# A change to a kernel

A Trainium2 kernel in raw Bass. Each change is traced through the code before it is run; then its result is given, and at the end why.

## The inputs

From the reference program:

~~~python
kernel_name = 'mk_adaln_attn_ffn_d1_seqx_r8_47c608'
~~~

The reference program's inputs, by name, type and shape:

~~~text
x: float32 [64, 32, 512]
itok_Bx16_0_63: int32 [64, 16]
itok_B_207_1644: int32 [64]
itok_B_0_30: int32 [64]
L0_cond_Wq: float32 [4096, 512]
L0_cond_Wk: float32 [1024, 512]
L0_cond_Wv: float32 [1024, 512]
L0_cond_Wo: float32 [512, 4096]
L0_cond_q_norm_w: float32 [128]
L0_cond_k_norm_w: float32 [128]
L0_cond_k_cache: float32 [64, 32, 8, 128]
L0_cond_v_cache: float32 [64, 32, 8, 128]
L0_attn_w_qkv: float32 [6144, 512]
L0_attn_w_dense: float32 [512, 4096]
L0_cond2_weights: float32 [32, 32, 32]
L0_ffn_W_base: float32 [512, 512]
L0_ffn_b_base: float32 [512]
L0_ffn_W_gate: float32 [8, 512]
L0_ffn_A: float32 [8, 16, 512]
L0_ffn_B: float32 [8, 512, 16]
~~~

## The kernel

This version passes the check below. Parts that the changes do not touch are left out, as marked.

~~~python
import math
from contextlib import ExitStack
import numpy as np
import concourse.bass as bass
from concourse import mybir
F32 = mybir.dt.float32
F32R = mybir.dt.float32r
BF16 = mybir.dt.bfloat16
I32 = mybir.dt.int32
ACT = mybir.ActivationFunctionType
ALU = mybir.AluOpType
AX = mybir.AxisListType
B, S, HID = 64, 32, 512
TOK = B * S
P = 128
D, HQ, HK = 128, 32, 8
G = HQ // HK
PAGES, PSIZE, NPP = 64, 32, 16
L = PSIZE * NPP
KC = HID // P
TILES = TOK // P
SEQ = P // S
NT = 4
SPAN = TOK // NT
BS = B // NT
# ... lines 26 to 28 left out
EPS = 1e-6
SCALE = 1.0 / math.sqrt(D)
OUT_OF_REACH = -1e30
HALF = D // 2
GS = G * S
def split_product(pe, out, a_hi, a_lo, b_hi, b_lo, start, stop):
    pe.matmul(out, a_hi, b_hi, start=start, stop=False)
# ... lines 36 to 114 stand in the diff
            for s in range(SEQ):
                r = slice(s * S, (s + 1) * S)
                sp.dma_start(len_i[r, :], a["lens_t"][s:s + 1, :].to_broadcast([S, TILES])).then_inc(const_loaded, 16)
                sp.dma_start(c["subj"][r, :], a["subj_t"][s:s + 1, :].to_broadcast([S, TILES])).then_inc(const_loaded, 16)
# ... lines 119 to 169 stand in the diff
                pool.iota(c["tok_i"][s * S:(s + 1) * S, :], pattern=[[0, 1]], base=0, channel_multiplier=1).then_inc(ident_step, 1)
            pool.wait_ge(ident_step, SEQ + 1)
            pool.iota(key_i[:, :], pattern=[[1, L]], base=0, channel_multiplier=0).then_inc(ident_step, 1)
# ... lines 173 to 245 stand in the diff
            def step(m):
# ... lines 247 to 272 stand in the diff
                                   freq.rearrange("p (o f) -> p o f", o=1).to_broadcast([P, TILES, HALF]), ALU.mult))
            magic = 1.5 * 2.0 ** 23
            step(dve.tensor_scalar(turns, angle, 1.0 / (2 * math.pi), magic, ALU.mult, ALU.add))
# ... lines 276 to 278 left out
            c3 = 2 * math.pi - c1 - c2
            for part in (c1, c2, c3):
# ... lines 281 to 286 stand in the diff
            for tab, row in ((tab_q, wq_row), (tab_k, wk_row)):
                for half in range(2):
                    cols = slice(half * HALF, (half + 1) * HALF)
                    other = slice((1 - half) * HALF, (2 - half) * HALF)
                    def w(part):
                        return row[:, part].rearrange("p (o f) -> p o f", o=1).to_broadcast([P, TILES, HALF])
# ... lines 293 to 304 stand in the diff
                dve.tensor_tensor(nw[:, 2, :], nw[:, 1, :], nw[:, 1, :], ALU.mult).then_inc(dve_step, 1)
                dve.wait_ge(dve_step, m + 3)
                dve.tensor_tensor(nw[:, 2, :], nw[:, 2, :], nw[:, 0, :], ALU.mult).then_inc(dve_step, 1)
                dve.wait_ge(dve_step, m + 4)
                dve.tensor_scalar(nw[:, 2, :], nw[:, 2, :], -0.5, 1.5, ALU.mult, ALU.add).then_inc(dve_step, 1)
# ... lines 310 to 360 stand in the diff
                        w = slice(k * 512, (k + 1) * 512)
# ... lines 362 to 397 stand in the diff
        N2 = 2 * HK
        Q = 4
        KEYS = L + S
        LOW = 224
        MASKS, ROWS = 4, 8
        LAST = B // 2 - 1
        k_pool = c["k_pool"][:, :].rearrange("p (a n) -> p a n", a=PAGES)
# ... lines 405 to 408 left out
        reach = hold(nc.sbuf_tensor("reach", [P, 2, KEYS], BF16))
        masked = hold(nc.sbuf_tensor("masked", [P, MASKS, KEYS], F32))
        probs = hold(nc.sbuf_tensor("probs", [P, ROWS, KEYS], F32))
        weights_t = hold(nc.sbuf_tensor("weights_t", [P, 2, L], F32))
# ... lines 413 to 418 stand in the diff
        rows_now = hold(nc.sbuf_tensor("rows_now", [P, 2, 4], I32))
        ps_scores = hold(nc.psum_tensor("ps_scores", [P, 2, 1024], F32))
# ... lines 421 to 423 left out
        pool_loaded = c["pool_loaded"]
# ... lines 425 to 431 left out
        exp_done = hold(nc.semaphore("exp_done"))
# ... lines 433 to 443 left out
        reach_done = hold(nc.semaphore("reach_done"))
# ... lines 445 to 483 left out
        def _(pool):
            def gather_v(b, slot):
                pool.tensor_copy(rows_now[:, slot, :], c["vrow"][:, bass.ds(b * 4, 4)]).then_inc(rows_ready, 1)
# ... lines 487 to 492 left out
            def gather_k(b, slot):
                for half in range(2):
                    first = half * NPP // 2
                    page = nc.values_load_multi_w_load_instructions(
                        c["table"][0:1, bass.ds(b * NPP + first, NPP // 2)], engines=(mybir.EngineType.Pool,), min_val=0, max_val=PAGES - 1,
                        skip_runtime_bounds_check_because="the reference's indices lie in the pool")[1]
                    for k in range(NPP // 2):
# ... lines 500 to 506 stand in the diff
            with pool.Fori(0, LAST) as i:
                for j in range(2):
                    b = i * 2 + j
                    pool.wait_ge(scores_done, b * HK + HK)
                    pool.sem_inc(pool_passed)
                    gather_k(b + 2, j)
                    pool.wait_ge(pv_done, b * HK + HK)
# ... lines 514 to 516 left out
        def _(act):
# ... lines 518 to 541 left out
            copy_o(2 * B - 1, 1, B - 1)
        @block.vector
        def _(dve):
# ... lines 545 to 555 stand in the diff
                dve.reciprocal(inv[:, k % ROWS:k % ROWS + 1], total[:, k % ROWS:k % ROWS + 1]).then_inc(inv_done, 1)
                dve.wait_ge(inv_done, n + 1)
                dve.tensor_scalar(probs[:, k % ROWS, 0:L], probs[:, k % ROWS, 0:L], inv[:, k % ROWS:k % ROWS + 1], None, ALU.mult).then_inc(w_done, 1)
# ... lines 559 to 587 left out
        def _(pe):
            pe.sem_inc(own_pv_done, 1)
            def scores(n, k, b):
                h, j = k % HK, (k // HK) % 2
                if h == 0:
                    pe.wait_ge(qk_loaded[j], (b - j) * 16 + 32)
                    pe.wait_ge(k_gathered, b + 1)
                if not isinstance(n, int) or n >= 2:
                    pe.wait_ge(shift_done, n - 1)
                keys = slice(h * PSIZE, (h + 1) * PSIZE)
                pe.matmul(ps_scores[:, k % 2, LOW:512], q_t[:, j, h, :], k_all[:, j, 0:9, keys], start=True, stop=True)
                pe.matmul(ps_scores[:, k % 2, 512:LOW + KEYS], q_t[:, j, h, :], k_all[:, j, 9:NPP + 1, keys],
                          start=True, stop=True).then_inc(scores_done, 1)
# ... lines 601 to 608 left out
            def pair_of(i, first, last):
                for k in range(N2):
# ... lines 611 to 615 left out
                    m.then_inc(turns_done, 1)
# ... lines 617 to 627 stand in the diff
                        pe.wait_ge(o_copied, i * Q + g + 1)
# ... lines 629 to 640 left out
        hold = opened.enter_context
        w_raw = hold(nc.sbuf_tensor(f"{name}_w_raw", [P, 2, G, HID], F32))
        w_hi = hold(nc.sbuf_tensor(f"{name}_w_hi", [P, 2, G, HID], F32R))
        w_lo = hold(nc.sbuf_tensor(f"{name}_w_lo", [P, 2, G, HID], F32R))
# ... lines 645 to 648 left out
        w_loaded = [hold(nc.semaphore(f"{name}_w_loaded{k}")) for k in range(2)]
        h_loaded = [hold(nc.semaphore(f"{name}_h_loaded{k}")) for k in range(2)]
        w_hi_done = hold(nc.semaphore(f"{name}_w_hi_done"))
        w_lo_done = hold(nc.semaphore(f"{name}_w_lo_done"))
# ... lines 653 to 657 left out
        UN = 2 * NT
# ... lines 659 to 763 left out
        hold = opened.enter_context
        BANKS = 6
        w_raw = hold(nc.sbuf_tensor("yv_w_raw", [P, KC, HK * D], F32))
        w_hi = hold(nc.sbuf_tensor("yv_w_hi", [P, KC, HK * D], F32R))
        w_lo = hold(nc.sbuf_tensor("yv_w_lo", [P, KC, HK * D], F32R))
        rows = hold(nc.sbuf_tensor("yv_rows", [P, 3, HK * D], F32))
        ps_v = hold(nc.psum_tensor("yv_ps", [P, BANKS, 512], F32))
        w_loaded = [hold(nc.semaphore(f"yv_w_loaded{k}")) for k in range(2)]
        w_hi_done = hold(nc.semaphore("yv_w_hi_done"))
        w_lo_done = hold(nc.semaphore("yv_w_lo_done"))
# ... lines 774 to 845 left out
        hold = opened.enter_context
        WC = 5 * D
        w_hi = hold(nc.sbuf_tensor("s4_w_hi", [P, 2, KC, WC], F32R))
        w_lo = hold(nc.sbuf_tensor("s4_w_lo", [P, 2, KC, WC], F32R))
# ... lines 850 to 852 left out
        scores = hold(nc.sbuf_tensor("s4_scores", [P, BS, S], F32))
# ... lines 854 to 860 left out
        ps_proj = hold(nc.psum_tensor("s4_ps_proj", [P, 2, 512], F32))
        ps_scores = hold(nc.psum_tensor("s4_ps_scores", [P, 4, GS], F32))
        ps_o = hold(nc.psum_tensor("s4_ps_o", [P, SEQ, 4, GS], F32))
        v_loaded = [hold(nc.semaphore(f"s4_v{k}_loaded")) for k in range(2)]
        w_hi_done = hold(nc.semaphore("s4_w_hi_done"))
        w_lo_done = hold(nc.semaphore("s4_w_lo_done"))
        proj_done = hold(nc.semaphore("s4_proj_done"))
        proj_free = hold(nc.semaphore("s4_proj_free"))
# ... lines 869 to 873 left out
        store_free = [hold(nc.semaphore(f"s4_store{k}_free")) for k in range(2)]
        block = hold(nc.Block())
        UN = 2 * NT
# ... lines 877 to 982 left out
            def project(n, k, grp, heads):
                w, span = (k // NT) % 2, k % NT
                if span == 0:
                    pe.wait_ge(w_lo_done, grp + 1)
                for r in heads:
                    pe.wait_ge(proj_free, n * PJ + r + 1)
                    for q in range(KC):
                        cols = slice(r * D, (r + 1) * D)
                        toks = slice(span * SPAN, (span + 1) * SPAN)
                        m = split_product(pe, ps_proj[:, (k * PJ + r) % 2, :], w_hi[:, w, q, cols], w_lo[:, w, q, cols],
                                          y_hi[:, q, toks], y_lo[:, q, toks], q == 0, q == KC - 1)
                    m.then_inc(proj_done, 1)
# ... lines 995 to 1028 left out
        hold = opened.enter_context
        y_t = hold(nc.sbuf_tensor("s6_y_t", [P, TILES, KC * P], F32))
        mix_bd, wb, wga, lb, bias, order_i = f["mix_bd"], f["wb"], f["wga"], f["lb"], f["bias"], f["order_i"]
# ... lines 1032 to 1079 left out
            def step(m):
                steps[0] += 1
                m.then_inc(step_done, 1)
                dve.wait_ge(step_done, steps[0])
# ... lines 1084 to 1158 left out
def build(nc, a, out, scratch):
    with ExitStack() as opened:
        hold = opened.enter_context
        ident = hold(nc.sbuf_tensor("ident", [P, P], F32))
        tok_i = hold(nc.sbuf_tensor("tok_i", [P, 1], I32))
        tok_f = hold(nc.sbuf_tensor("tok_f", [P, 1], F32))
        subj = hold(nc.sbuf_tensor("subj", [P, TILES], I32))
        table = hold(nc.sbuf_tensor("table", [1, B * NPP], I32))
        causal = hold(nc.sbuf_tensor("causal", [P, S], F32))
        own_seq = hold(nc.sbuf_tensor("own_seq", [P, SEQ], F32))
        c = dict(ident=ident, tok_i=tok_i, tok_f=tok_f, subj=subj, table=table, causal=causal, own_seq=own_seq)
        with ExitStack() as parts:
            keep = parts.enter_context
            c.update(k_pool=keep(nc.sbuf_tensor("k_pool", [P, PAGES * HK * PSIZE], F32)),
                     pool_loaded=keep(nc.semaphore("pool_loaded")),
# ... lines 1174 to 1180 stand in the diff
        y_cleared = hold(nc.semaphore("y_cleared"))
        x2 = y[:, :, :].rearrange("p k n -> p (k n)").rearrange("p (t n) -> p t n", n=HID)
        x_loaded = hold(nc.semaphore("x2_loaded"))
        with ExitStack() as parts:
            y_hi = parts.enter_context(nc.sbuf_tensor("y_hi", [P, KC, TOK], F32R))
            y_lo = parts.enter_context(nc.sbuf_tensor("y_lo", [P, KC, TOK], F32R))
            w_raw = parts.enter_context(nc.sbuf_tensor("s4_w_raw", [P, KC, 5 * D], F32))
            w_loaded = parts.enter_context(nc.semaphore("s4_w_loaded"))
# ... lines 1189 to 1196 left out
        f = dict(mix_bd=hold(nc.sbuf_tensor("s6_mix_bd", [P, TILES, P], F32)),
                 wb=hold(nc.sbuf_tensor("s6_wb", [P, KC, HID], F32)),
                 wga=hold(nc.sbuf_tensor("s6_wga", [P, KC, E + ER], F32)),
                 lb=hold(nc.sbuf_tensor("s6_lb", [P, HID], F32)),
                 bias=hold(nc.sbuf_tensor("s6_bias", [P, HID], F32)),
                 order_i=hold(nc.sbuf_tensor("s6_order_i", [P, E], I32)),
# ... lines 1203 to 1223 left out
def kernel(x, itok_Bx16_0_63, itok_B_207_1644, itok_B_0_30, L0_cond_Wq, L0_cond_Wk, L0_cond_Wv, L0_cond_Wo,
# ... lines 1225 to 1227 left out
    from concourse.bass_utils import run_bass_kernel_spmd
# ... lines 1229 to 1235 stand in the diff
        "x": laid(x),
        "xT": laid(x.T),
        "w1": laid(w1.reshape(12, 512, KC, P).transpose(0, 3, 2, 1).reshape(12, P, KC * 512)),
# ... lines 1239 to 1262 left out
    scratch = {
        "qT": nc.dram_tensor("qT_scratch", (B, D, HK, GS), F32).ap(),
        "kT": nc.dram_tensor("kT_scratch", (B, D, 2, GS), F32).ap(),
        "v": nc.dram_tensor("v_scratch", (TOK, HK * D), F32).ap(),
        "oT": nc.dram_tensor("oT_scratch", (B, D, HK, GS), F32).ap(),
        "aT": nc.dram_tensor("aT_scratch", (B, D, HK, GS), F32).ap(),
# ... lines 1269 to 1272 left out
~~~

## The check

Each version is built for the chip and then run in the instruction-level simulator with its race detector on. The run must end, and the outputs must be finite and agree with the reference within bounds. A version can fail by a data race, a semaphore race, a deadlock, NaN or inf, wrong values, a read of memory that it has not written, or a refusal by the build. The simulator fills memory that was never written with NaN and refuses most reads of bytes that still belong to an earlier tile. The race detector takes semaphore waits and drains, with what follows from them, as order. Queue order serves between TensorE's matmuls and transposes, except in the row-tile case below; on another engine it does not order a compute instruction's write after an earlier compute instruction's read, whatever the distance. It also counts as data races, when nothing orders them, two engines on one PSUM bank and 32-partition quadrant, reads included; two matmuls from different row tiles of one tiling mode into one bank and quadrant; and two Pool instructions in which different Q7 cores both read or both write the same 16 partitions, the cores being counted from each operand's start partition. A wait on an engine's compute instruction covers its earlier compute instructions. Most reads of SBUF or PSUM bytes last written under another tensor's name are refused, padding included.

## Change 1, to the kernel above

~~~diff
--- before.py
+++ after.py
@@ -36,79 +36,88 @@
     pe.matmul(out, a_hi, b_lo, start=False, stop=False)
     return pe.matmul(out, a_lo, b_hi, start=False, stop=stop)
 def stage1(nc, c, a, scratch):
-    CB = 12
+    VU = 2 * (TILES // 2)
     UN = TILES // 2
+    QR = HK * UN
     with ExitStack() as opened:
         hold = opened.enter_context
         k_pool = c["k_pool"]
         quarter = PAGES // 4 * HK * PSIZE
-        x_raw = k_pool[:, 0:quarter].rearrange("p (k n) -> p k n", k=2)
+        x_raw = k_pool[:, 0:quarter].rearrange("p (s k n) -> p s k n", s=2, k=KC)
+        tab_q = k_pool[:, quarter:2 * quarter].rearrange("p (k t d) -> p k t d", k=2, d=D)
+        tab_k = k_pool[:, 2 * quarter:3 * quarter].rearrange("p (t k d) -> p k t d", k=2, d=D)
+        early = k_pool[:, 3 * quarter:4 * quarter]
         x_hi = hold(nc.sbuf_tensor("x_hi", [P, KC, TOK], F32R))
         x_lo = hold(nc.sbuf_tensor("x_lo", [P, KC, TOK], F32R))
-        w_raw = hold(nc.sbuf_tensor("w_raw", [P, 2, KC * 512], F32))
+        w_raw = hold(nc.sbuf_tensor("w_raw", [P, KC * 512], F32))
         w_hi = hold(nc.sbuf_tensor("w_hi", [P, 2, KC * 512], F32R))
         w_lo = hold(nc.sbuf_tensor("w_lo", [P, 2, KC * 512], F32R))
-        tab_q = k_pool[:, quarter:2 * quarter].rearrange("p (k t d) -> p k t d", k=2, d=D)
-        tab_k = k_pool[:, 2 * quarter:3 * quarter].rearrange("p (k t d) -> p k t d", k=2, d=D)
-        squares = hold(nc.sbuf_tensor("squares", [P, 2, 1024], BF16))
-        unit_rows = k_pool[:, 3 * quarter:3 * quarter + 1024]
+        squares = hold(nc.sbuf_tensor("squares", [P, 2, D], BF16))
         turning = hold(nc.sbuf_tensor("turning", [P, 2, 1024], F32))
-        by_cos = k_pool[:, 3 * quarter + 1024:3 * quarter + 2048]
-        by_sin = k_pool[:, 3 * quarter + 2048:3 * quarter + 3072]
+        by_cos = hold(nc.sbuf_tensor("by_cos", [P, 1024], F32))
+        by_sin = hold(nc.sbuf_tensor("by_sin", [P, 1024], F32))
         turned = hold(nc.sbuf_tensor("turned", [P, 2, 1024], F32))
-        sumsq = hold(nc.sbuf_tensor("sumsq", [P, 2, 8], F32))
+        sums = hold(nc.sbuf_tensor("sums", [P, HK + 2, TILES * G], F32))
         root = hold(nc.sbuf_tensor("root", [P, 2, 8], F32))
         nw = hold(nc.sbuf_tensor("nw", [P, 4, 8], F32))
         eps = hold(nc.sbuf_tensor("eps", [P, 1], F32))
-        key_i = turned[:, 1, 0:L].bitcast(I32)
         ps_proj = hold(nc.psum_tensor("ps_proj", [P, 2, 2, 512], F32))
         ps_turn = hold(nc.psum_tensor("ps_turn", [P, 2, 2, 512], F32))
-        x_loaded0 = hold(nc.semaphore("x_loaded0"))
-        x_loaded1 = hold(nc.semaphore("x_loaded1"))
+        x_loaded = [hold(nc.semaphore(f"x_loaded{k}")) for k in range(2)]
         x_hi_done = hold(nc.semaphore("x_hi_done"))
         x_lo_done = hold(nc.semaphore("x_lo_done"))
-        w_loaded0 = hold(nc.semaphore("w_loaded0"))
-        w_loaded1 = hold(nc.semaphore("w_loaded1"))
+        w_loaded = hold(nc.semaphore("w_loaded"))
         w_hi_done = hold(nc.semaphore("w_hi_done"))
         w_lo_done = hold(nc.semaphore("w_lo_done"))
         proj_done = hold(nc.semaphore("proj_done"))
         proj_free = hold(nc.semaphore("proj_free"))
+        squared = hold(nc.semaphore("squared"))
         root_done = hold(nc.semaphore("root_done"))
         dve_step = hold(nc.semaphore("dve_step"))
         halves_done = hold(nc.semaphore("halves_done"))
         rotated = hold(nc.semaphore("rotated"))
         turn_done = hold(nc.semaphore("turn_done"))
         turned_done = hold(nc.semaphore("turned_done"))
-        store0_free = hold(nc.semaphore("store0_free"))
-        store1_free = hold(nc.semaphore("store1_free"))
+        store_free = [hold(nc.semaphore(f"store{k}_free")) for k in range(2)]
         v_copied = hold(nc.semaphore("v_copied"))
         eps_set = hold(nc.semaphore("eps_set"))
         const_loaded = hold(nc.semaphore("const_loaded"))
         pos_ready = hold(nc.semaphore("pos_ready"))
         sines = hold(nc.semaphore("sines"))
+        tables_done = hold(nc.semaphore("tables_done"))
         ident_step = hold(nc.semaphore("ident_step"))
         own_set = hold(nc.semaphore("own_set"))
+        q_root_done = hold(nc.semaphore("q_root_done"))
+        q_inv_step = hold(nc.semaphore("q_inv_step"))
+        q_inv_done = hold(nc.semaphore("q_inv_done"))
+        q_scale_done = hold(nc.semaphore("q_scale_done"))
         block = hold(nc.Block())
-        x_loaded = [x_loaded0, x_loaded1]
-        w_loaded = [w_loaded0, w_loaded1]
-        store_free = [store0_free, store1_free]
         angle = turning[:, 0, :].rearrange("p (t f) -> p t f", f=HALF)
         turns = turning[:, 1, :].rearrange("p (t f) -> p t f", f=HALF)
         sin_t = by_cos[:, :].rearrange("p (t f) -> p t f", f=HALF)
         cos_t = by_sin[:, :].rearrange("p (t f) -> p t f", f=HALF)
-        freq = turned[:, 0, 0:HALF]
-        wq_row = turned[:, 0, 128:256]
-        wk_row = turned[:, 0, 256:384]
-        len_i = turned[:, 0, 512:512 + TILES].bitcast(I32)
-        pos_f = turned[:, 0, 640:640 + TILES]
+        key_i = early[:, 0:L].bitcast(I32)
+        freq = early[:, 512:512 + HALF]
+        wq_row = early[:, 640:768]
+        wk_row = early[:, 768:896]
+        len_i = early[:, 1024:1024 + TILES].bitcast(I32)
+        pos_f = early[:, 1152:1152 + TILES]
+        NQ = HK * TILES * G
+        q_sums = sums[:, 0:HK, :].rearrange("p h n -> p (h n)")
+        q_root = k_pool[:, quarter:quarter + NQ]
+        q_mean = k_pool[:, quarter + NQ:quarter + 2 * NQ]
+        q_inv = k_pool[:, quarter + 2 * NQ:quarter + 3 * NQ]
+        q_step = k_pool[:, quarter + 3 * NQ:quarter + 4 * NQ]
         @block.sync
         def _(sp):
-            sp.sem_inc(store_free[0], 16)
-            sp.sem_inc(store_free[1], 16)
             for k in range(2):
-                sp.dma_start(x_raw[:, k, :], a["xT"][k * P:(k + 1) * P, :]).then_inc(x_loaded[k], 16)
-            for k in range(2):
-                sp.dma_start(w_raw[:, k, :], a["w1"][k]).then_inc(w_loaded[k], 16)
+                sp.sem_inc(store_free[k], 16)
+            def load_x(span):
+                src = a["xT"][:, span * SPAN:(span + 1) * SPAN].rearrange("(k p) n -> p k n", p=P)
+                sp.dma_start(x_raw[:, span % 2, :, :], src).then_inc(x_loaded[span % 2], 16)
+            load_x(0)
+            sp.dma_start(w_raw[:, :], a["w1"][0]).then_inc(w_loaded, 16)
+            load_x(1)
             sp.dma_start(freq, a["freq"].to_broadcast([P, HALF])).then_inc(const_loaded, 16)
             sp.dma_start(wq_row, a["qw"].to_broadcast([P, D])).then_inc(const_loaded, 16)
             sp.dma_start(wk_row, a["kw"].to_broadcast([P, D])).then_inc(const_loaded, 16)
@@ -119,51 +128,53 @@
                 sp.dma_start(c["vrow"][r, :], a["table_t"][s:s + 1, :].to_broadcast([S, B * 4])).then_inc(const_loaded, 16)
             sp.dma_start(c["len_all"][:, :], a["lens"].to_broadcast([P, B])).then_inc(const_loaded, 16)
             sp.dma_start(c["table"][0:1, :], a["table"]).then_inc(const_loaded, 16)
-            for k in range(2, KC):
-                sp.wait_ge(x_lo_done, k - 1)
-                sp.dma_start(x_raw[:, k % 2, :], a["xT"][k * P:(k + 1) * P, :]).then_inc(x_loaded[k % 2], 16)
+            for span in range(2, NT):
+                sp.wait_ge(x_lo_done, span - 1)
+                load_x(span)
             def load_pool(first, last):
-                cols = slice(first * quarter // 4, last * quarter // 4)
+                cols = slice(first, last)
                 sp.dma_start(k_pool[:, cols], a["kpool"][:, cols]).then_inc(c["pool_loaded"], 16)
-            sp.wait_ge(x_lo_done, KC)
-            load_pool(0, 4)
             def block_of(i, cb, kind):
-                if kind != "v":
-                    sp.wait_ge(w_lo_done, i * 2 + cb + 1)
-                    sp.dma_start(w_raw[:, cb, :],
-                                 a["w1"][bass.ds(i * 2 + cb + 2, 1)].rearrange("o p n -> p (o n)")).then_inc(w_loaded[cb], 16)
+                blk = cb if kind == "v" else i * 2 + cb + 2
+                if not (kind == "k" and cb == 1):
+                    sp.wait_ge(w_lo_done, blk + 1)
+                    sp.dma_start(w_raw[:, :],
+                                 a["w1"][bass.ds(blk + 1, 1)].rearrange("o p n -> p (o n)")).then_inc(w_loaded, 16)
                 for u in range(UN):
-                    n = i * 2 * UN + cb * UN + u
                     b0 = u * 2 * SEQ
-                    if kind == "q":
-                        dst = scratch["qT"][b0:b0 + 2 * SEQ, :, bass.ds(i * 2 + cb, 1), :].rearrange("b p o n -> p b (o n)")
-                    elif kind == "k":
-                        dst = scratch["kT"][b0:b0 + 2 * SEQ, :, cb, :].rearrange("b p n -> p b n")
-                    else:
-                        dst = scratch["v"][u * 2 * P:(u + 1) * 2 * P, cb * 512:(cb + 1) * 512].rearrange("(t p) n -> p t n", p=P)
                     if kind == "v":
                         sp.wait_ge(v_copied, cb * UN + u + 1)
+                        dst = scratch["v"][u * 2 * P:(u + 1) * 2 * P, cb * 512:(cb + 1) * 512].rearrange("(t p) n -> p t n", p=P)
                         src = turned[:, u % 2, :].rearrange("p (t n) -> p t n", t=2)
                     else:
-                        sp.wait_ge(turned_done, n + 3)
+                        sp.wait_ge(turned_done, i * 2 * UN + cb * UN + u + 3)
                         src = turned[:, u % 2, :].rearrange("p (b n) -> p b n", n=GS)
+                        if kind == "q":
+                            dst = scratch["qT"][b0:b0 + 2 * SEQ, :, bass.ds(i * 2 + cb, 1), :].rearrange("b p o n -> p b (o n)")
+                        else:
+                            dst = scratch["kT"][b0:b0 + 2 * SEQ, :, cb, :].rearrange("b p n -> p b n")
                     sp.dma_start(dst, src).then_inc(store_free[u % 2], 16)
-                    if kind == "v" and cb * UN + u < 12:
-                        load_pool(4 + cb * UN + u, 5 + cb * UN + u)
+                    if kind == "k" and cb == 1:
+                        first = 2 * quarter + u * 4 * D
+                        load_pool(first, first + 4 * D)
+            block_of(0, 0, "v")
+            sp.wait_ge(x_lo_done, NT)
+            load_pool(0, quarter)
+            block_of(0, 1, "v")
+            sp.wait_ge(tables_done, 1)
+            load_pool(3 * quarter, 4 * quarter)
             with sp.Fori(0, 4) as i:
                 for cb in range(2):
                     block_of(i, cb, "q")
-            for cb in range(2):
-                block_of(4, cb, "k")
-            sp.wait_ge(rotated, 1 + 10 * UN)
-            for cb in range(2):
-                block_of(5, cb, "v")
+            block_of(4, 0, "k")
+            sp.wait_ge(q_scale_done, SEQ * G)
+            load_pool(quarter, 2 * quarter)
+            block_of(4, 1, "k")
             for k in range(2):
-                sp.wait_ge(store_free[k], 16 + 16 * CB * UN // 2)
+                sp.wait_ge(store_free[k], 16 + 16 * 12 * UN // 2)
             sp.wait_ge(const_loaded, 16 * (5 + 3 * SEQ))
         @block.gpsimd
         def _(pool):
-            pool.sem_inc(rotated, 1)
             pool.memset(c["ident"][:, :], 0.0).then_inc(ident_step, 1)
             for s in range(SEQ):
                 pool.wait_ge(ident_step, s + 1)
@@ -173,73 +184,90 @@
             pool.wait_ge(ident_step, SEQ + 2)
             pool.affine_select(out=c["ident"][:, :], in_=c["ident"][:, :], compare_op=ALU.not_equal, fill=1.0,
                                base=0, pattern=[[-1, P]], channel_multiplier=1).then_inc(ident_step, 1)
-            pool.wait_ge(x_hi_done, KC)
-            pool.tensor_tensor(x_lo[:, KC - 1, :], x_raw[:, (KC - 1) % 2, :], x_hi[:, KC - 1, :].bitcast(F32), ALU.subtract).then_inc(x_lo_done, 1)
-            with pool.Fori(0, 10) as cb:
-                for u in range(UN):
-                    pool.wait_ge(halves_done, cb * UN + u + 1)
-                    pool.wait_ge(turn_done, cb * UN + u + 1)
-                    pool.tensor_tensor(turning[:, u % 2, :], by_cos[:, :], by_sin[:, :], ALU.add).then_inc(rotated, 1)
+            pool.wait_ge(q_inv_done, 1)
+            inv4 = q_inv.rearrange("p (h t g) -> p h t g", h=HK, g=G)
+            scale4 = c["q_scale"][:, :, :].rearrange("p (t q) h -> p q h t", q=SEQ)
+            for q in range(SEQ):
+                for g in range(G):
+                    pool.tensor_copy(scale4[g * S:(g + 1) * S, q, :, :], inv4[q * S:(q + 1) * S, :, :, g]).then_inc(q_scale_done, 1)
         @block.scalar
         def _(act):
-            for k in range(KC):
-                act.wait_ge(x_loaded[k % 2], 16 * (k // 2 + 1))
-                act.activation(x_hi[:, k, :], x_raw[:, k % 2, :], ACT.Copy).then_inc(x_hi_done, 1)
-                if k == 0:
-                    act.wait_ge(w_loaded[0], 16)
-                    act.activation(w_hi[:, 0, :], w_raw[:, 0, :], ACT.Copy).then_inc(w_hi_done, 1)
-            act.wait_ge(pos_ready, 1)
-            act.activation(sin_t, angle, ACT.Sin).then_inc(sines, 1)
-            act.activation(cos_t, angle, ACT.Sin, scale=0.5).then_inc(sines, 1)
-            act.wait_ge(eps_set, 1)
-            def roots(n, u):
-                act.wait_ge(proj_done, n + 1)
+            act.sem_inc(turned_done, 2)
+            def x_high(span):
+                toks = slice(span * SPAN, (span + 1) * SPAN)
+                act.wait_ge(x_loaded[span % 2], 16 * (span // 2 + 1))
+                act.activation(x_hi[:, :, toks], x_raw[:, span % 2, :, :], ACT.Copy).then_inc(x_hi_done, 1)
+            def split(slot, load, q):
+                part = slice(q * 512, (q + 1) * 512)
+                if q == 0:
+                    act.wait_ge(w_loaded, load * 16 + 16)
+                act.activation(w_hi[:, slot, part], w_raw[:, part], ACT.Copy).then_inc(w_hi_done, 1)
+            def squares_of(r, blk, u):
+                act.wait_ge(proj_done, r + VU + 1)
                 for t in range(2):
                     for g in range(G):
-                        h = t * G + g
-                        m = act.activation(squares[:, u % 2, h * D:(h + 1) * D], ps_proj[:, u % 2, t, g * D:(g + 1) * D], ACT.Square,
-                                           accum_out=sumsq[:, u % 2, h:h + 1])
-                m.then_inc(root_done, 1)
-                act.wait_ge(root_done, n * 2 + 1)
-                act.activation(root[:, u % 2, :], sumsq[:, u % 2, :], ACT.Sqrt, bias=eps[:, 0:1], scale=1.0 / D).then_inc(root_done, 1)
-            def turn_copy(n, half, u):
-                act.wait_ge(turn_done, n + 3)
+                        col = (2 * u + t) * G + g
+                        m = act.activation(squares[:, g % 2, :], ps_proj[:, u % 2, t, g * D:(g + 1) * D], ACT.Square,
+                                           accum_out=sums[:, bass.ds(blk, 1), col:col + 1].rearrange("p o n -> p (o n)"))
+                m.then_inc(squared, 1)
+            def root_of(cb, u):
+                r = QR + cb * UN + u
+                act.wait_ge(squared, r + 1)
+                act.activation(root[:, u % 2, :], sums[:, HK + cb, u * 8:(u + 1) * 8], ACT.Sqrt, bias=eps[:, 0:1], scale=1.0 / D).then_inc(root_done, 1)
+            def turn_copy(r, half, u):
+                act.wait_ge(turn_done, r + 3)
                 act.wait_ge(store_free[u % 2], half * 16 + 16)
                 for t in range(2):
                     src = ps_turn[:, u % 2, t, :].rearrange("p (g b s) -> p g b s", g=G, b=SEQ)
                     dst = turned[:, u % 2, t * 512:(t + 1) * 512].rearrange("p (b g s) -> p g b s", g=G, b=SEQ)
                     m = act.activation(dst, src, ACT.Copy)
                 m.then_inc(turned_done, 1)
-            def split(slot, load, q):
-                part = slice(q * 512, (q + 1) * 512)
-                if q == 0:
-                    act.wait_ge(w_loaded[slot], load * 16 + 16)
-                act.activation(w_hi[:, slot, part], w_raw[:, slot, part], ACT.Copy).then_inc(w_hi_done, 1)
+            def v_copy(cb, u):
+                n = cb * UN + u
+                act.wait_ge(proj_done, n + 1)
+                act.wait_ge(store_free[u % 2], n // 2 * 16 + 16)
+                for t in range(2):
+                    m = act.activation(turned[:, u % 2, t * 512:(t + 1) * 512], ps_proj[:, u % 2, t, :], ACT.Copy)
+                m.then_inc(v_copied, 1)
             def block_of(i, cb, kind):
                 for u in range(UN):
-                    n = i * 2 * UN + cb * UN + u
-                    if kind == "v":
-                        act.wait_ge(proj_done, n + 1)
-                        act.wait_ge(store_free[u % 2], (i * UN + cb * (UN // 2) + u // 2) * 16 + 16)
-                        for t in range(2):
-                            m = act.activation(turned[:, u % 2, t * 512:(t + 1) * 512], ps_proj[:, u % 2, t, :], ACT.Copy)
-                        m.then_inc(v_copied, 1)
-                    else:
-                        if not (kind == "k" and cb == 1 and u >= UN - 2):
-                            roots(n + 2, u)
-                        turn_copy(n, i * UN + cb * (UN // 2) + u // 2, u)
-                    if u < KC and not (kind == "v" and cb == 1):
-                        split((cb + 1) % 2, i + cb, u)
-            act.sem_inc(turned_done, 2)
-            roots(0, 0)
-            roots(1, 1)
+                    r = i * 2 * UN + cb * UN + u
+                    ahead = i * 2 + cb + (u + 2) // UN
+                    if not (kind == "k" and cb == 1 and u >= UN - 2):
+                        squares_of(r + 2, ahead, (u + 2) % UN)
+                        if kind == "k":
+                            root_of(cb + (u + 2) // UN, (u + 2) % UN)
+                    turn_copy(r, VU // 2 + i * UN + cb * (UN // 2) + u // 2, u)
+                    if u < KC and not (kind == "k" and cb == 1):
+                        split((cb + 1) % 2, i * 2 + cb + 3, u)
+                    if kind == "k" and cb == 0 and u == 0:
+                        act.activation(q_root, q_sums, ACT.Sqrt, bias=eps[:, 0:1], scale=1.0 / D).then_inc(q_root_done, 1)
+            x_high(0)
+            for q in range(KC):
+                split(0, 0, q)
+            x_high(1)
+            for cb in range(2):
+                for u in range(UN):
+                    if cb == 0 and 0 < u < 3:
+                        x_high(u + 1)
+                    if cb == 0 and u == 5:
+                        act.wait_ge(pos_ready, 1)
+                        act.activation(sin_t, angle, ACT.Sin).then_inc(sines, 1)
+                        act.activation(cos_t, angle, ACT.Sin, scale=0.5).then_inc(sines, 1)
+                    v_copy(cb, u)
+                    if u < KC:
+                        split((cb + 1) % 2, cb + 1, u)
+            act.wait_ge(eps_set, 1)
+            for u in range(2):
+                squares_of(u, 0, u)
             with act.Fori(0, 4) as i:
                 for cb in range(2):
                     block_of(i, cb, "q")
+            act.wait_ge(rotated, QR)
+            for u in range(2):
+                root_of(0, u)
             for cb in range(2):
                 block_of(4, cb, "k")
-            for cb in range(2):
-                block_of(5, cb, "v")
         @block.vector
         def _(dve):
             steps = [0]
@@ -247,26 +275,27 @@
                 steps[0] += 1
                 m.then_inc(dve_step, 1)
                 dve.wait_ge(dve_step, steps[0])
-            dve.sem_inc(proj_free, 2)
+            def x_low(span):
+                toks = slice(span * SPAN, (span + 1) * SPAN)
+                dve.wait_ge(x_hi_done, span + 1)
+                dve.tensor_tensor(x_lo[:, :, toks], x_raw[:, span % 2, :, :], x_hi[:, :, toks].bitcast(F32), ALU.subtract).then_inc(x_lo_done, 1)
+            def split(blk, slot, q):
+                part = slice(q * 512, (q + 1) * 512)
+                dve.wait_ge(w_hi_done, blk * KC + q + 1)
+                m = dve.tensor_tensor(w_lo[:, slot, part], w_raw[:, part], w_hi[:, slot, part].bitcast(F32), ALU.subtract)
+                if q == KC - 1:
+                    m.then_inc(w_lo_done, 1)
             dve.memset(eps[:, :], EPS).then_inc(eps_set, 1)
-            for k in range(KC - 1):
-                dve.wait_ge(x_hi_done, k + 1)
-                dve.tensor_tensor(x_lo[:, k, :], x_raw[:, k % 2, :], x_hi[:, k, :].bitcast(F32), ALU.subtract).then_inc(x_lo_done, 1)
-                if k == 0:
-                    dve.wait_ge(w_hi_done, 1)
-                    dve.tensor_tensor(w_lo[:, 0, :], w_raw[:, 0, :], w_hi[:, 0, :].bitcast(F32), ALU.subtract).then_inc(w_lo_done, 1)
+            x_low(0)
+            for q in range(KC):
+                split(0, 0, q)
+            for span in range(1, NT):
+                x_low(span)
+            for q in range(KC):
+                split(1, 1, q)
             dve.wait_ge(const_loaded, 16 * (5 + 3 * SEQ))
             dve.wait_ge(ident_step, SEQ + 3)
             step(dve.tensor_copy(c["tok_f"][:, :], c["tok_i"][:, :]))
-            step(dve.tensor_copy(c["key_f"][:, :], key_i[:, :]))
-            step(dve.tensor_scalar(c["vrow"][:, :], c["vrow"][:, :], float(PSIZE), c["tok_f"][:, 0:1], ALU.mult, ALU.add))
-            step(dve.tensor_scalar(c["subj"][:, :], c["subj"][:, :], float(S), c["tok_f"][:, 0:1], ALU.mult, ALU.add))
-            step(dve.tensor_copy(c["len_f"][:, :], c["len_all"][:, :]))
-            step(dve.tensor_scalar(c["causal"][:, :], c["key_f"][:, 0:S], c["tok_f"][:, 0:1], OUT_OF_REACH, ALU.is_gt, ALU.mult))
-            dve.memset(c["own_seq"][:, :], 0.0).then_inc(own_set, 1)
-            dve.wait_ge(own_set, 1)
-            for s in range(SEQ):
-                dve.memset(c["own_seq"][s * S:(s + 1) * S, s:s + 1], 1.0).then_inc(own_set, 1)
             step(dve.tensor_copy(pos_f, len_i))
             step(dve.tensor_scalar(pos_f, pos_f, c["tok_f"][:, 0:1], None, ALU.add))
             step(dve.tensor_tensor(angle, pos_f.rearrange("p (t o) -> p t o", o=1).to_broadcast([P, TILES, HALF]),
@@ -281,6 +310,15 @@
                 step(dve.scalar_tensor_tensor(out=angle, in0=turns, scalar=-part, in1=angle, op0=ALU.mult, op1=ALU.add))
             edge = math.pi * (1 - 1e-7)
             dve.tensor_scalar(angle, angle, edge, -edge, ALU.min, ALU.max).then_inc(pos_ready, 1)
+            step(dve.tensor_copy(c["key_f"][:, :], key_i[:, :]))
+            step(dve.tensor_scalar(c["vrow"][:, :], c["vrow"][:, :], float(PSIZE), c["tok_f"][:, 0:1], ALU.mult, ALU.add))
+            step(dve.tensor_scalar(c["subj"][:, :], c["subj"][:, :], float(S), c["tok_f"][:, 0:1], ALU.mult, ALU.add))
+            step(dve.tensor_copy(c["len_f"][:, :], c["len_all"][:, :]))
+            step(dve.tensor_scalar(c["causal"][:, :], c["key_f"][:, 0:S], c["tok_f"][:, 0:1], OUT_OF_REACH, ALU.is_gt, ALU.mult))
+            dve.memset(c["own_seq"][:, :], 0.0).then_inc(own_set, 1)
+            dve.wait_ge(own_set, 1)
+            for s in range(SEQ):
+                dve.memset(c["own_seq"][s * S:(s + 1) * S, s:s + 1], 1.0).then_inc(own_set, 1)
             dve.wait_ge(sines, 2)
             step(dve.tensor_tensor(cos_t, cos_t, cos_t, ALU.mult))
             step(dve.tensor_scalar(cos_t, cos_t, -2.0, 1.0, ALU.mult, ALU.add))
@@ -293,12 +331,15 @@
                     step(dve.tensor_tensor(tab[:, 0, :, cols], cos_t, w(cols), ALU.mult))
                     step(dve.tensor_tensor(tab[:, 1, :, cols], sin_t, w(other), ALU.mult))
                 step(dve.tensor_scalar(tab[:, 1, :, 0:HALF], tab[:, 1, :, 0:HALF], -1.0, None, ALU.mult))
+            dve.sem_inc(tables_done, 1)
+            for q in range(KC):
+                split(2, 0, q)
             before = steps[0]
-            def unit(i, cb, u, tab):
-                n = i * 2 * UN + cb * UN + u
-                m = n * 6 + before
-                ss, rt = sumsq[:, u % 2, :], root[:, u % 2, :]
-                dve.wait_ge(root_done, n * 2 + 2)
+            def norm(cb, u):
+                k = cb * UN + u
+                m = k * 6 + before
+                ss, rt = sums[:, HK + cb, u * 8:(u + 1) * 8], root[:, u % 2, :]
+                dve.wait_ge(root_done, k + 1)
                 dve.tensor_scalar(nw[:, 0, :], ss, 1.0 / D, EPS, ALU.mult, ALU.add).then_inc(dve_step, 1)
                 dve.reciprocal(nw[:, 1, :], rt).then_inc(dve_step, 1)
                 dve.wait_ge(dve_step, m + 2)
@@ -310,51 +351,69 @@
                 dve.wait_ge(dve_step, m + 5)
                 dve.tensor_tensor(nw[:, 3, :], nw[:, 2, :], nw[:, 1, :], ALU.mult).then_inc(dve_step, 1)
                 dve.wait_ge(dve_step, m + 6)
-                dve.tensor_tensor(unit_rows[:, :].rearrange("p (h d) -> p h d", d=D),
-                                  ps_proj[:, u % 2, :, :].rearrange("p t (g d) -> p (t g) d", d=D),
-                                  nw[:, 3, :].rearrange("p (h o) -> p h o", o=1).to_broadcast([P, 8, D]),
-                                  ALU.mult).then_inc(proj_free, 1)
-                dve.wait_ge(proj_free, n + 3)
-                dve.wait_ge(rotated, n + 1)
-                for t in range(2):
-                    q3 = unit_rows[:, t * 512:(t + 1) * 512].rearrange("p (g d) -> p g d", d=D)
-                    cos3 = tab[:, 0, 2 * u + t, :].rearrange("p (o d) -> p o d", o=1).to_broadcast([P, G, D])
-                    dve.tensor_tensor(by_cos[:, t * 512:(t + 1) * 512].rearrange("p (g d) -> p g d", d=D), q3, cos3, ALU.mult)
-                    for half in range(2):
-                        cols = slice(half * HALF, (half + 1) * HALF)
-                        other = slice((1 - half) * HALF, (2 - half) * HALF)
-                        sin3 = tab[:, 1, 2 * u + t, cols].rearrange("p (o d) -> p o d", o=1).to_broadcast([P, G, HALF])
-                        k = dve.tensor_tensor(by_sin[:, t * 512:(t + 1) * 512].rearrange("p (g d) -> p g d", d=D)[:, :, cols],
-                                              q3[:, :, other], sin3, ALU.mult)
-                k.then_inc(halves_done, 1)
-            def split(cb, slot, q):
-                part = slice(q * 512, (q + 1) * 512)
-                dve.wait_ge(w_hi_done, (cb - 1) * KC + q + 2)
-                m = dve.tensor_tensor(w_lo[:, slot, part], w_raw[:, slot, part], w_hi[:, slot, part].bitcast(F32), ALU.subtract)
-                if q == KC - 1:
-                    m.then_inc(w_lo_done, 1)
+            def rotate(r, u, tab, norms):
+                tiles = slice(2 * u, 2 * u + 2)
+                rows4 = ps_proj[:, u % 2, :, :].rearrange("p t (g d) -> p t g d", d=D)
+                cos4 = by_cos[:, :].rearrange("p (t g d) -> p t g d", t=2, d=D)
+                sin4 = by_sin[:, :].rearrange("p (t g d) -> p t g d", t=2, d=D)
+                dve.wait_ge(proj_done, r + VU + 1)
+                dve.tensor_tensor(cos4, rows4, tab[:, 0, tiles, :].rearrange("p t (o d) -> p t o d", o=1).to_broadcast([P, 2, G, D]), ALU.mult)
+                for half in range(2):
+                    cols = slice(half * HALF, (half + 1) * HALF)
+                    other = slice((1 - half) * HALF, (2 - half) * HALF)
+                    m = dve.tensor_tensor(sin4[:, :, :, cols], rows4[:, :, :, other],
+                                          tab[:, 1, tiles, cols].rearrange("p t (o d) -> p t o d", o=1).to_broadcast([P, 2, G, HALF]), ALU.mult)
+                m.then_inc(proj_free, 1)
+                if norms:
+                    norm(*norms)
+                dve.wait_ge(proj_free, r + 1)
+                dve.wait_ge(turn_done, r + 1)
+                m = dve.tensor_tensor(turning[:, u % 2, :], by_cos[:, :], by_sin[:, :], ALU.add)
+                if norms:
+                    m.then_inc(halves_done, 1)
+                    dve.wait_ge(halves_done, norms[0] * UN + u + 1)
+                    m = dve.tensor_tensor(turning[:, u % 2, :].rearrange("p (h d) -> p h d", d=D),
+                                          turning[:, u % 2, :].rearrange("p (h d) -> p h d", d=D),
+                                          nw[:, 3, :].rearrange("p (h o) -> p h o", o=1).to_broadcast([P, 8, D]), ALU.mult)
+                m.then_inc(rotated, 1)
+            def q_norm():
+                dve.wait_ge(q_root_done, 1)
+                dve.tensor_scalar(q_mean, q_sums, 1.0 / D, EPS, ALU.mult, ALU.add).then_inc(q_inv_step, 1)
+                dve.reciprocal(q_inv, q_root).then_inc(q_inv_step, 1)
+                dve.wait_ge(q_inv_step, 2)
+                dve.tensor_tensor(q_step, q_inv, q_inv, ALU.mult).then_inc(q_inv_step, 1)
+                dve.wait_ge(q_inv_step, 3)
+                dve.tensor_tensor(q_step, q_step, q_mean, ALU.mult).then_inc(q_inv_step, 1)
+                dve.wait_ge(q_inv_step, 4)
+                dve.tensor_scalar(q_step, q_step, 0.5 * SCALE, -1.5 * SCALE, ALU.mult, ALU.add).then_inc(q_inv_step, 1)
+                dve.wait_ge(q_inv_step, 5)
+                dve.tensor_tensor(q_inv, q_step, q_inv, ALU.mult).then_inc(q_inv_done, 1)
             with dve.Fori(0, 4) as i:
                 for cb in range(2):
                     for u in range(UN):
-                        unit(i, cb, u, tab_q)
+                        rotate(i * 2 * UN + cb * UN + u, u, tab_q, None)
                         if 1 <= u <= KC:
-                            split(i * 2 + cb + 1, (cb + 1) % 2, u - 1)
+                            split(i * 2 + cb + 3, (cb + 1) % 2, u - 1)
             for cb in range(2):
                 for u in range(UN):
-                    unit(4, cb, u, tab_k)
-                    if 1 <= u <= KC:
-                        split(9 + cb, (cb + 1) % 2, u - 1)
-            for q in range(KC):
-                split(11, 1, q)
+                    rotate(QR + cb * UN + u, u, tab_k, (cb, u))
+                    if cb == 0 and 1 <= u <= KC:
+                        split(11, 1, u - 1)
+                    if cb == 0 and u == KC + 1:
+                        q_norm()
         @block.tensor
         def _(pe):
             def project(n, blk, slot, u):
                 if u == 0:
                     pe.wait_ge(w_lo_done, blk + 1)
-                if isinstance(n, int) and n >= 82:
-                    pe.wait_ge(v_copied, n - 81)
+                if isinstance(blk, int) and blk == 0 and u % 2 == 0:
+                    pe.wait_ge(x_lo_done, u // 2 + 1)
+                if isinstance(n, int) and n < VU + 2:
+                    if n >= 2:
+                        pe.wait_ge(v_copied, n - 1)
                 else:
-                    pe.wait_ge(proj_free, n + 1)
+                    pe.wait_ge(proj_free, n - VU - 1)
+                    pe.wait_ge(squared, n - VU - 1)
                 for t in range(2):
                     cols = slice((2 * u + t) * P, (2 * u + t + 1) * P)
                     for k in range(KC):
@@ -362,36 +421,32 @@
                         m = split_product(pe, ps_proj[:, u % 2, t, :], x_hi[:, k, cols], x_lo[:, k, cols],
                                           w_hi[:, slot, w], w_lo[:, slot, w], k == 0, k == KC - 1)
                 m.then_inc(proj_done, 1)
-            def turn(n, u):
-                pe.wait_ge(rotated, n + 2)
-                pe.wait_ge(turned_done, n + 1)
+            def turn(r, u):
+                pe.wait_ge(rotated, r + 1)
+                pe.wait_ge(turned_done, r + 1)
                 for t in range(2):
                     for g in range(G):
                         j = t * G + g
                         m = pe.transpose(ps_turn[:, u % 2, t, g * P:(g + 1) * P], turning[:, u % 2, j * P:(j + 1) * P], c["ident"][:, :])
                 m.then_inc(turn_done, 1)
-            def block_of(i, cb, kind):
+            def block_of(i, cb, last):
                 for u in range(UN):
-                    n = i * 2 * UN + cb * UN + u
-                    blk = i * 2 + cb
+                    r = i * 2 * UN + cb * UN + u
+                    blk = i * 2 + cb + 2
                     if u < UN - 2:
-                        project(n + 2, blk, cb, u + 2)
-                    elif not (kind == "v" and cb == 1):
-                        project(n + 2, blk + 1, 1 - cb, u + 2 - UN)
-                    if kind != "v":
-                        turn(n, u)
+                        project(r + VU + 2, blk, cb, u + 2)
+                    elif not last:
+                        project(r + VU + 2, blk + 1, 1 - cb, u + 2 - UN)
+                    turn(r, u)
             pe.sem_inc(turn_done, 2)
-            pe.wait_ge(x_lo_done, KC)
+            for n in range(VU + 2):
+                project(n, n // UN, n // UN % 2, n % UN)
             pe.wait_ge(ident_step, SEQ + 3)
-            project(0, 0, 0, 0)
-            project(1, 0, 0, 1)
             with pe.Fori(0, 4) as i:
                 for cb in range(2):
-                    block_of(i, cb, "q")
+                    block_of(i, cb, False)
             for cb in range(2):
-                block_of(4, cb, "k")
-            for cb in range(2):
-                block_of(5, cb, "v")
+                block_of(4, cb, cb == 1)
 def stage2(nc, c, a, scratch):
     with ExitStack() as opened:
         hold = opened.enter_context
@@ -413,6 +468,7 @@
         own_w = hold(nc.sbuf_tensor("own_w", [P, 2, Q * S], F32))
         own_t = hold(nc.sbuf_tensor("own_t", [P, 2, Q, GS], F32))
         o_t = hold(nc.sbuf_tensor("o_t", [P, 2, Q * GS], F32))
+        scale_now = hold(nc.sbuf_tensor("scale_now", [P, 2, HK], F32))
         shift = hold(nc.sbuf_tensor("shift", [P, ROWS], F32))
         total = hold(nc.sbuf_tensor("total", [P, ROWS], F32))
         inv = hold(nc.sbuf_tensor("inv", [P, ROWS], F32))
@@ -500,7 +556,7 @@
                         m = pool.tensor_copy(k_all[:, slot, first + k, :], k_pool[:, bass.ds(page[k], 1), :].rearrange("p o n -> p (o n)"))
                 m.then_inc(k_gathered, 1)
             gather_v(0, 0)
-            pool.wait_ge(pool_loaded, 16 * 13)
+            pool.wait_ge(pool_loaded, 16 * (3 + TILES // 2))
             gather_k(0, 0)
             gather_k(1, 1)
             gather_v(1, 1)
@@ -545,11 +601,13 @@
             def reach_of(b, slot):
                 dve.tensor_scalar(reach[:, slot, 0:L], c["key_f"][:, :], c["len_f"][:, bass.ds(b, 1)], OUT_OF_REACH,
                                   ALU.is_ge, ALU.mult).then_inc(reach_done, 1)
+                dve.tensor_copy(scale_now[:, slot, :], c["q_scale"][:, bass.ds(b, 1), :].rearrange("p o h -> p (o h)")).then_inc(reach_done, 1)
             def lowest(n, k, b):
                 dve.wait_ge(scores_done, n + 1)
-                dve.wait_ge(reach_done, b + 2)
+                dve.wait_ge(reach_done, b * 2 + 3)
                 dve.sem_inc(dve_passed)
-                dve.tensor_tensor_reduce(masked[:, k % MASKS, :], ps_scores[:, k % 2, LOW:LOW + KEYS], reach[:, (k // HK) % 2, :], -SCALE,
+                dve.tensor_tensor_reduce(masked[:, k % MASKS, :], ps_scores[:, k % 2, LOW:LOW + KEYS], reach[:, (k // HK) % 2, :],
+                                         scale_now[:, (k // HK) % 2, k % HK:k % HK + 1],
                                          3.0e38, ALU.add, ALU.min, shift[:, k % ROWS:k % ROWS + 1]).then_inc(shift_done, 1)
             def normalise(n, k):
                 dve.wait_ge(exp_done, n + 1)
@@ -617,11 +675,11 @@
                     if k % Q == Q - 1:
                         pe.wait_ge(own_w_done, i * Q + g + 1)
                         pe.transpose(ps_own[:, 0:GS], own_w[:, g % 2, :], c["ident"][:, :]).then_inc(own_turned, 1)
+                    if not (last and k >= N2 - 3):
+                        scores(n + 3, k + 3, i * 2 + (k + 3) // HK)
                     if k % Q == 0 and not (first and k == 0):
                         before = (g - 1) % Q
                         own_values(i * Q + g - 1, before, i if g > 0 else i - 1)
-                    if not (last and k >= N2 - 3):
-                        scores(n + 3, k + 3, i * 2 + (k + 3) // HK)
                     if h == 0:
                         pe.wait_ge(v_loaded[j], i * 64 + 64)
                     if k % Q == 0:
@@ -1174,7 +1232,8 @@
                      key_f=keep(nc.sbuf_tensor("key_f", [P, L], F32)),
                      vrow=keep(nc.sbuf_tensor("vrow", [P, B * 4], I32)),
                      len_all=keep(nc.sbuf_tensor("len_all", [P, B], I32)),
-                     len_f=keep(nc.sbuf_tensor("len_f", [P, B], F32)))
+                     len_f=keep(nc.sbuf_tensor("len_f", [P, B], F32)),
+                     q_scale=keep(nc.sbuf_tensor("q_scale", [P, B, HK], F32)))
             stage1(nc, c, a, scratch)
             stage2(nc, c, a, scratch)
         y = hold(nc.sbuf_tensor("y", [P, KC, TOK], F32))
@@ -1229,7 +1288,7 @@
     def laid(v):
         return np.ascontiguousarray(np.asarray(v))
     x = np.asarray(x).reshape(TOK, HID)
-    w1 = np.concatenate([np.asarray(L0_cond_Wq), np.asarray(L0_cond_Wk), np.asarray(L0_cond_Wv)], 0)
+    w1 = np.concatenate([np.asarray(L0_cond_Wv), np.asarray(L0_cond_Wq), np.asarray(L0_cond_Wk)], 0)
     wqkv = np.asarray(L0_attn_w_qkv)
     w2 = np.concatenate([wqkv[:HQ * D].reshape(HK, G * D, HID), wqkv[HQ * D:(HQ + HK) * D].reshape(HK, D, HID)], 1)
     arrays = {
~~~

### Trace

**Step 1. The hunks in order.**
- Constants: `VU`=16, `UN`=8, `QR`=64; `TILES`=16, quarter=4096 floats. `x_raw`, `tab_q`, `tab_k` and `early` are views of `k_pool`. `w_raw` has one slot, `by_cos`/`by_sin` get their own tensors, `sums` [P,10,64] replaces `sumsq`. New semaphores: `squared`, `tables_done`, `q_*`.
- SP: x loaded by span, one `w_loaded`, V blocks first, pool quarters loaded at four points.
- Pool: the rotation add is removed, `q_scale` copies are added.
- ACT: `squares_of`, `root_of`, `v_copy`, one batched `q_root`.
- DVE: `rotate` reads `ps_proj` directly, `norm` moves after it, `q_norm` is new.
- PE: `project` waits on `v_copied`, or on `proj_free` and `squared`; 18 projections precede the loop.
- Stage 2: `scale_now`, `reach_done` by twos, pool count 16·11, scores issued before own values.
- Build: `q_scale` [P,64,8]; `w1` order V, Q, K.

**Step 2. Views and space.** `x_raw` is 2·4·512 = 4096 floats, each table 2·16·128 = 4096, and `early` ends its last view at 1168. `NQ` = 8·16·4 = 512, so four of them fill 2048 floats of the old `tab_q`. Stage 1 changes by -8192 (w_raw) -3584 (squares) +8192 (by_*) +2496 (sums) +2048 (q_scale) = +960 bytes per partition. The growth is small.

**Step 3. Weight slot.** SP waits `w_lo_done >= blk + 1` before it loads block blk+1 into the single `w_raw`. First trip: V cb 0 gives blk 0, wait 1, load block 1. Q at i=0, cb=0 gives blk 2, wait 3, load block 3. K cb 0 gives blk 10, wait 11, load block 11. The DVE subtraction raising `w_lo_done` itself waited on `w_hi_done`, so ACT's reads are covered as well. ACT's `split` for load i*2+cb+3 waits (load+1)·16: load 3 waits 64, after four loads. The counts close.

**Step 4. x and the first pool load.** Span 2 reuses slot 0 after `x_lo_done >= 1`, and span 3 reuses slot 1 after 2. `load_pool(0, quarter)` follows `x_lo_done >= 4`. `load_pool(3*quarter, ...)` follows `tables_done`, a `sem_inc` placed after `step` waits that observe every table write and every read of `early`. Those close.

**Step 5. PE and ps_proj reuse.** V: n=2 waits `v_copied >= 1`, and n=17 waits 16. The next, n=18 (r=2, bank pair 0), waits `proj_free >= 1` and `squared >= 1`, so both readers of unit r=0 have finished before the overwrite. n=16 and 17 wait `v_copied` 15 and 16. The writer is ordered after both readers.

**Step 6. Are the two readers ordered against each other?** Removing the `root_done` wait ahead of the PSUM read makes this the next question. ACT, r=0:
`act.wait_ge(proj_done, r + VU + 1)`, which is 17, then eight Square activations on `ps_proj[:, 0, t, ...]`, then `squared`.
DVE, r=0:
`dve.wait_ge(proj_done, r + VU + 1)`, also 17, then three `tensor_tensor` ops with `rows4 = ps_proj[:, u % 2, :, :]`, then `proj_free`.
Both touch the two banks of pair 0 on all four quadrants. An order needs DVE to wait on `squared` or something later on ACT, or ACT to wait on `proj_free` or something later on DVE. DVE's waits before the r=0 read are `sines`, `w_hi_done` up to block 2's split, and `proj_done`; ACT raises those in its V section, before `squares_of(0)`. ACT's waits before `squares_of(0)` are `eps_set`, `store_free`, `w_loaded` and `proj_done`, none raised after `rotate(0)` reads. Neither side is ordered.

The page "PSUM — Partial Sum Buffer" of the Trainium skill says ScalarE and VectorE on one bank and quadrant collide even when both only read, and that colliding reads mostly return wrong data. The stated check counts this pair as a race too.

**Step 7. Middle and last trips.** At r=30 (u=6) ACT waits `proj_done` 47 and DVE waits 47. The only nearby cross links are PE's: project n=46 was after `squared >= 29` and `proj_free >= 29`, which covers unit 28, not unit 30. At r=79 both wait 96. In the K phase `norm` does wait on `root_done`, but it is called after the three PSUM reads and `proj_free`, too late for them. The pair stays open on every trip.

**Step 8. The `root` slot in the K phase.** ACT at r=64 runs `squares_of(66)` and then `root_of` for k=2, writing `root[:, 0]`. Its chain is `proj_done` 83, from n=82, which needs `proj_free >= 65`. That is raised inside `rotate(64)` before `norm(0)` does `dve.reciprocal(nw[:, 1, :], rt)` on `root[:, 0]`. PE's previous turn only establishes `rotated >= 64`, the end of rotate(63). Nothing places the reciprocal before ACT's overwrite, so this is a second unordered pair, in SBUF.

**Step 9. `turning` and `by_*`.** The add waits `turn_done >= r + 1`; with PE's initial 2, this means turn(r-2) finished, and that freed slot u%2. The add reading `by_cos`/`by_sin` waits `proj_free >= r + 1`, covering both products. The next rotate overwrites `by_cos`: is that ordered after the add's read? Its wait `proj_done >= r+18` comes from project n=r+17, issued before turn(r-1) is required, so it does not cover add r. DVE queue order alone does not order a write after an earlier read under the stated detector rule, so this is another open pair.

**Step 10. q scale path.** `act.wait_ge(rotated, QR)` at 64 covers the last reads of `tab_q` before `q_root` is written, and root_of's `squared >= 67` covers all Q sums. Pool waits `q_inv_done`, and SP reloads that quarter after `q_scale_done >= 16`. The copies total 4·4 = 16. The sign works: q_step = 0.5·SCALE·x - 1.5·SCALE is the negative Newton factor, matching the old `-SCALE`.

**Step 11. Stage 2.** Pool loads: 1 + 1 + 1 + 8 = 11, and 3 + 16//2 = 11. `reach_done` now rises 2 per b; the left-out prologue hides the start value. No deadlock shows in the printed lines.

**Step 12. Weighing.** The unordered ACT and DVE reads of one PSUM bank pair come first, at r=0, and recur in all 80 units on every schedule as a missing order. The `by_*` and `root` reuses are later faults of the same kind. The arithmetic looks consistent and no cycle appears, so the forecast is a data race report.

Verdict before the run: it fails with a data race (chance of passing: 4 in 100).

### Result

The version failed with a data race.

~~~text
PsumBankConflict: PSUM bank conflict (core 0): Activation READ(ps_proj) and the earlier DVE READ(ps_proj) both use PSUM bank 0, partitions 0-31, and nothing orders them: the earlier instruction is DVE instruction #52 and engine Activation is only synchronized with DVE instructions through #49.
Prior Instruction I-1938 : DVE TensorTensor out=[dt.float32@by_sin_set+64:[[1024, 128], [128, 8], [1, 64]]] in=[dt.float32@ps_proj_set:[[2048, 128], [128, 8], [1, 64]], dt.float32@k_pool_set+6208:[[16384, 128], [128, 2], [0, 4], [1, 64]]] op=AluOpType.mult  update:S[proj_free]++1
Current Instruction I-451 : ACT Activation wait:S[proj_done]>=17 out=[dt.bfloat16@squares_set:[[256, 128], [1, 128]], dt.float32@sums_set:[[640, 128], [1, 1]]] in=[dt.float32@ps_proj_set:[[2048, 128], [1, 128]], 0, 1, 0] func=ActivationFunctionType.Square 
~~~

## Trying a fix

Step 6 names this fault: ACT's `proj_done` >= 17 lets I-451 read `ps_proj` beside DVE #52, I-1938, ordered only through #49. DVE must wait for `squared`. Steps 8 and 9 name the `root` and `by_cos`/`by_sin` reuses, which also need waits.

~~~diff
--- before.py
+++ after.py
@@ -214,4 +214,6 @@
                 r = QR + cb * UN + u
                 act.wait_ge(squared, r + 1)
+                if r >= QR + 2:
+                    act.wait_ge(halves_done, r - QR - 1)
                 act.activation(root[:, u % 2, :], sums[:, HK + cb, u * 8:(u + 1) * 8], ACT.Sqrt, bias=eps[:, 0:1], scale=1.0 / D).then_inc(root_done, 1)
             def turn_copy(r, half, u):
@@ -358,4 +360,5 @@
                 sin4 = by_sin[:, :].rearrange("p (t g d) -> p t g d", t=2, d=D)
                 dve.wait_ge(proj_done, r + VU + 1)
+                dve.wait_ge(squared, r + 1)
                 dve.tensor_tensor(cos4, rows4, tab[:, 0, tiles, :].rearrange("p t (o d) -> p t o d", o=1).to_broadcast([P, 2, G, D]), ALU.mult)
                 for half in range(2):
@@ -377,4 +380,5 @@
                                           nw[:, 3, :].rearrange("p (h o) -> p h o", o=1).to_broadcast([P, 8, D]), ALU.mult)
                 m.then_inc(rotated, 1)
+                dve.wait_ge(rotated, r + 1)
             def q_norm():
                 dve.wait_ge(q_root_done, 1)
~~~

Squares of unit r precede turn_copy(r-2), so `squared` closes no cycle. Waiting for `rotated` drains the `by_*` reads, and `halves_done` >= k-1 follows the reciprocal that read the reused `root` slot. No space is added. What may still show is hidden: repeated writes to the two `squares` slots without a wait, and the stage 2 changes around left-out lines. The printed counts close, so a pass is likelier than not. Chance of passing: 73 in 100.

The patched version failed with a data race.

~~~text
RaceCondition: Single-core race (core 0)
WRITE(squares) without proper synchronization with prior op WRITE(squares) which is Activation instruction #51, but this WRITE is only synchronized with Activation instructions through #48.
Prior Instruction I-451 : ACT Activation wait:S[proj_done]>=17 out=[dt.bfloat16@squares_set:[[256, 128], [1, 128]], dt.float32@sums_set:[[640, 128], [1, 1]]] in=[dt.float32@ps_proj_set:[[2048, 128], [1, 128]], 0, 1, 0] func=ActivationFunctionType.Square 
Current Instruction I-453 : ACT Activation out=[dt.bfloat16@squares_set:[[256, 128], [1, 128]], dt.float32@sums_set+2:[[640, 128], [1, 1]]] in=[dt.float32@ps_proj_set+256:[[2048, 128], [1, 128]], 0, 1, 0] func=ActivationFunctionType.Square 
~~~

### A second try, on top of the first

The PSUM conflict is gone, so that cause was right; the patch left another race behind it. In `squares_of(0, 0, 0)`, I-451 (instruction #51, g = 0) and I-453 (g = 2, input offset 256) both write `squares[:, 0, :]`, because the output is now indexed by `g % 2`. The later write is ordered only through #48. Change 1 shrank `squares` from 1024 columns per unit slot to two 128-column slots and dropped the `root_done` wait. The same slip recurs between g = 1 and 3, between t = 0 and 1, and across units. Separate columns for both units would cost 3584 more bytes per partition, and the printed stage 1 tensors total about 210332 of roughly 212992. A step semaphore orders each reuse and needs no space.

~~~diff
--- before.py
+++ after.py
@@ -73,4 +73,5 @@
         proj_free = hold(nc.semaphore("proj_free"))
         squared = hold(nc.semaphore("squared"))
+        square_step = hold(nc.semaphore("square_step"))
         root_done = hold(nc.semaphore("root_done"))
         dve_step = hold(nc.semaphore("dve_step"))
@@ -208,7 +209,13 @@
                     for g in range(G):
                         col = (2 * u + t) * G + g
+                        j = t * G + g
+                        if j > 0 and j % 2 == 0:
+                            act.wait_ge(square_step, r * 7 + j)
                         m = act.activation(squares[:, g % 2, :], ps_proj[:, u % 2, t, g * D:(g + 1) * D], ACT.Square,
                                            accum_out=sums[:, bass.ds(blk, 1), col:col + 1].rearrange("p o n -> p (o n)"))
+                        if j < 2 * G - 1:
+                            m.then_inc(square_step, 1)
                 m.then_inc(squared, 1)
+                act.wait_ge(squared, r + 1)
             def root_of(cb, u):
                 r = QR + cb * UN + u
~~~

Each unit raises `square_step` seven times. Waits at j = 2, 4 and 6 for r * 7 + j cover every write two places back, and the closing `squared` >= r + 1 covers the next unit. All awaited increments come from ACT instructions already issued, so no cycle arises. One semaphore is added and no SBUF. Later code has still not run: the norm phase, the q scale copies and stage 2 with its left-out lines may hide another fault. Chance of passing: 76 in 100.

The patched version passed the check.

The run of the second patch confirms that the PSUM pair and the `squares` reuse are closed; the patched version was not run on a chip. The first patched run could not show the first of these alone: it stopped at the third Square of unit 0, before DVE's first read of `ps_proj`. The first try also called the repeated `squares` writes hidden, but they stand in printed lines. The patch orders both. No printed line reads `squares`, so the `square_step` waits change no value there and serve the check; the `squared` wait on DVE is the part that cures the PSUM collision. The patch gives up the overlap of DVE's products of a unit with ACT's squares of the same unit, and of one unit's last add with the next unit's products. The `rotated` wait adds nothing for `by_*` in the K blocks, and PE's `squared` wait is now redundant. The `halves_done` wait was never tested alone.

## Why change 1 failed

In the kernel before the change, DVE's read of `ps_proj` stood after `root_done, n * 2 + 2`, raised after ACT's squares and square root. The repair needs only one direction: ACT's next squares on those banks follow a projection that waited `proj_free`.

The deciding rule, two engines on one bank and quadrant with reads included, stands in the stated check and the PSUM page. That page reports `PSUM_COLLISION` and mostly wrong data for ScalarE and VectorE reads that overlap, so a chip can be harmed as well. That is not run here.

The second fault has its own rule. The check takes waits and drains as order and names queue order only between TensorE instructions. The first patched run shows that the check does not take the queue as order between two ACT writes to the same bytes, with one instruction between them. Before the change each Square of a unit wrote its own 128 columns, and the `root_done` wait stood before that slot was used again.

The trace in hindsight. The forecast was right; step 6 decided it with the reported pair. No step found the unordered writes to `squares`, and step 12's list of later faults leaves them out.

- Step 6 is false in "ACT raises those": PE raises `proj_done`. Its DVE wait list omits `x_hi_done` (raised by ACT), `const_loaded`, `ident_step`, `own_set` and `dve_step`; its ACT list omits `x_loaded` and `pos_ready`.
- Step 7 "stays open on every trip" and step 12 "in all 80 units" are false. DVE's `split` after `rotate` waits `w_hi_done`, which ACT raises after the next unit's squares. This orders u=2 to 5 in nine blocks, 36 units. Unit r=65 is ordered too: `norm(0, 0)` waits `root_done`, and ACT issues `root_of(0, 0)` after `squares_of(65)`. So 37 of the 80 units are ordered, and step 7's "The only nearby cross links are PE's" is false. r=0, 30 and 79 stay open.

The `root` pair of step 8 holds by the code, and so does the `by_*` pair of step 9 in the Q blocks; in the K blocks the `halves_done` wait covers the add, which step 9 does not say. No message names either pair. The patched version orders both, with `halves_done` before the `root` overwrite and `rotated, r + 1` after the add. Step 11 rested on a left-out prologue.

To carry over. When a PSUM read moves ahead of a wait that also kept it behind another engine's read, check for an order between the two readers, direct or through other engines: a shared wait on the producer gives none, and ScalarE and VectorE reads of one bank and quadrant collide. When a scratch output shrinks, check that every reuse of its bytes is ordered by a wait, a drain or what follows from them, even if nothing reads it; on an engine other than TensorE the check does not take the queue for that.
